# A change to a kernel

A Trainium2 kernel in Tile for eight cores. Each change is traced through the code before it is run; then its result is given, and at the end why.

## The inputs

From the reference program:

~~~python
kernel_name = 'mk_decoder_preln_d1_seqx_r8_5eba38'
~~~

The reference program's inputs, by name, type and shape, before any split over the cores:

~~~text
x: bfloat16 [2, 256, 512]
ctx_4096: bfloat16 [2, 512, 512]
L0_attn_norm_w: bfloat16 [512]
L0_attn_in_proj_w: bfloat16 [18560, 512]
L0_attn_conv_w: bfloat16 [10240, 4]
L0_attn_conv_b: bfloat16 [10240]
L0_attn_dt_bias: bfloat16 [128]
L0_attn_A_log: bfloat16 [128]
L0_attn_Dp: bfloat16 [128]
L0_attn_gnorm_w: bfloat16 [8192]
L0_attn_out_proj_w: bfloat16 [512, 8192]
L0_xattn_x1_scale: bfloat16 [1]
L0_xattn_x1_zp: bfloat16 [1]
L0_xattn_x2_scale: bfloat16 [1]
L0_xattn_x2_zp: bfloat16 [1]
L0_ffn_W: bfloat16 [512, 512]
L0_ffn_b: bfloat16 [512]
L0_ffn_A: bfloat16 [512, 32]
L0_ffn_Bmat: bfloat16 [32, 512]
L0_ffn_LiMEs: bfloat16 [8, 32]
~~~

## The kernel

This version passes the check below.

~~~python
import concourse.bass as bass
import concourse.tile as tile
from concourse import mybir
from concourse.kernels.custom_comms.mesh import tile_mesh_allgather_device, tile_mesh_alltoall_device
AX = ("core_a", "core_b", "hbm")
BF = mybir.dt.bfloat16
F32 = mybir.dt.float32
ACT = mybir.ActivationFunctionType
ALU = mybir.AluOpType
AXX = mybir.AxisListType.X
RG = [list(range(8))]
EPS = 1e-5
MAGIC = 12582912.0
def input_shard_spec():
    return {
        "ctx_4096": ("core_a", None, None),
        "L0_attn_dt_bias": (AX,),
        "L0_attn_A_log": (AX,),
        "L0_attn_Dp": (AX,),
        "L0_attn_gnorm_w": (AX,),
        "L0_attn_out_proj_w": (None, AX),
    }
def kernel(tc, ins, outs):
    nc = tc.nc
    E = mybir.EngineType
    with (
        nc.allow_non_contiguous_dma(reason="small parameter columns"),
        tc.sbuf_pool(name="const", bufs=1) as cp,
        tc.sbuf_pool(name="big", bufs=1) as bp,
        tc.sbuf_pool(name="work", bufs=2) as wk,
        tc.sbuf_pool(name="small", bufs=4) as sm,
        tc.psum_pool(name="psA", bufs=4) as psA,
        tc.psum_pool(name="psO", bufs=4) as psO,
        tc.manual_schedule(engines={E.Activation, E.PE, E.DVE, E.Pool}),
    ):
        body(tc, ins, outs, cp, bp, wk, sm, psA, psO)
def body(tc, ins, outs, cp, bp, wk, sm, psA, psO):
    nc = tc.nc
    V, S, G, PE, SY = nc.vector, nc.scalar, nc.gpsimd, nc.tensor, nc.sync
    out = outs[0]
    xf = ins["x"][:, :, :].rearrange("b t d -> (b t) d")
    inw = ins["L0_attn_in_proj_w"]
    cw = ins["L0_attn_conv_w"]
    cb = ins["L0_attn_conv_b"]
    pid = nc.partition_id()
    def pa(shape, dt=F32):
        return psA.tile(shape, dt, name="pa")
    def po(shape, dt=F32):
        return psO.tile(shape, dt, name="po")
    xr = xf.rearrange("(c p) d -> p c d", p=128)
    x_c = []
    for c in range(4):
        t = bp.tile([128, 512], BF, name=f"x_{c}")
        (SY if c % 2 == 0 else S).dma_start(out=t[:], in_=xr[:, c, :])
        x_c.append(t)
    S.preload_act_table_set("natural_log_exp_and_others")
    wb_n = bp.tile([128, 512], BF, name="wb_n")
    wc_n = bp.tile([128, 512], BF, name="wc_n")
    SY.dma_start(out=wb_n[:], in_=inw[bass.ds(16384 + pid * 128, 128), :])
    SY.dma_start(out=wc_n[:], in_=inw[bass.ds(17408 + pid * 128, 128), :])
    wdt_n = bp.tile([16, 512], BF, name="wdt_n")
    SY.dma_start(out=wdt_n[:], in_=inw[bass.ds(18432 + pid * 16, 16), :])
    whid_n, wgate_n = [], []
    for q in range(4):
        t = bp.tile([128, 2, 512], BF, name=f"whid_{q}")
        SY.dma_start(out=t[:], in_=inw[bass.ds(8192 + pid * 1024 + q * 256, 256), :].rearrange("(a p) d -> p a d", p=128))
        whid_n.append(t)
    for q in range(4):
        t = bp.tile([128, 2, 512], BF, name=f"wgate_{q}")
        SY.dma_start(out=t[:], in_=inw[bass.ds(pid * 1024 + q * 256, 256), :].rearrange("(a p) d -> p a d", p=128))
        wgate_n.append(t)
    qp = cp.tile([128, 4], BF, name="qp")
    for i, n in enumerate(("x1_scale", "x1_zp", "x2_scale", "x2_zp")):
        SY.dma_start(out=qp[:, i:i + 1], in_=ins["L0_xattn_" + n][:].unsqueeze(0).to_broadcast([128, 1]))
    x_own = bp.tile([128, 256], BF, name="x_own")
    for h in range(2):
        SY.dma_start(out=x_own[64 * h:64 * h + 64, :], in_=xf[bass.ds(pid * 64, 64), h * 256:(h + 1) * 256])
    ctx_sb = bp.tile([128, 4, 512], BF, name="ctx_sb")
    SY.dma_start(out=ctx_sb[:], in_=ins["ctx_4096"][:, :, :].rearrange("b (a p) d -> p (b a) d", p=128))
    wo_r = ins["L0_attn_out_proj_w"][:, :].rearrange("(a p) c -> p a c", p=128)
    wo_n = [bp.tile([128, 4, 512], BF, name=f"wo_{q}") for q in range(2)]
    def load_wo(q):
        SY.dma_start(out=wo_n[q][:], in_=wo_r[:, :, q * 512:(q + 1) * 512])
    wf_n = bp.tile([128, 4, 512], BF, name="wf_n")
    fA = bp.tile([128, 4, 32], BF, name="fA")
    fB = cp.tile([128, 512], BF, name="fB")
    fLs = cp.tile([16, 2, 32], BF, name="fLs")
    V.memset(fLs[:], 0.0)
    fbb = cp.tile([128, 256], BF, name="fbb")
    fb8 = cp.tile([16, 8], BF, name="fb8")
    def load_ffn():
        SY.dma_start(out=fA[:], in_=ins["L0_ffn_A"][:, :].rearrange("(a p) r -> p a r", p=128))
        for q in range(2):
            SY.dma_start(out=fLs[8 * q:8 * q + 8, q, :], in_=ins["L0_ffn_LiMEs"][:, :])
        SY.dma_start(out=fb8[:], in_=ins["L0_ffn_b"][0:8].unsqueeze(0).to_broadcast([16, 8]))
        SY.dma_start(out=wf_n[:], in_=ins["L0_ffn_W"][:, :].rearrange("(a p) d -> p a d", p=128))
        for q in range(4):
            SY.dma_start(out=fB[32 * q:32 * q + 32, :], in_=ins["L0_ffn_Bmat"][:, :])
        for h in range(2):
            SY.dma_start(out=fbb[64 * h:64 * h + 64, :],
                         in_=ins["L0_ffn_b"][h * 256:(h + 1) * 256].unsqueeze(0).to_broadcast([64, 256]))
    identf = cp.tile([128, 128], F32, name="identf")
    V.memset(identf[:], 0.0)
    tri = cp.tile([128, 128], BF, name="tri")
    V.memset(tri[:], 1.0)
    ones = cp.tile([128, 128], BF, name="ones")
    V.memset(ones[:], 1.0)
    G.affine_select(out=identf[:], in_=identf[:], compare_op=ALU.not_equal, fill=1.0, base=0,
                    pattern=[[-1, 128]], channel_multiplier=1)
    G.affine_select(out=tri[:], in_=tri[:], compare_op=ALU.is_ge, fill=0.0, base=0,
                    pattern=[[1, 128]], channel_multiplier=-1)
    normw = cp.tile([128, 4], BF, name="normw")
    G.dma_start(out=normw[:], in_=ins["L0_attn_norm_w"][:].rearrange("(a p) -> p a", p=128))
    dtb = cp.tile([128, 16], BF, name="dtb")
    G.dma_start(out=dtb[:], in_=ins["L0_attn_dt_bias"][:].unsqueeze(0).to_broadcast([128, 16]))
    alog = cp.tile([128, 16], BF, name="alog")
    G.dma_start(out=alog[:], in_=ins["L0_attn_A_log"][:].unsqueeze(0).to_broadcast([128, 16]))
    cw2 = cp.tile([128, 20, 4], BF, name="cw2")
    for h in range(2):
        for t in range(2):
            G.dma_start(out=cw2[64 * h:64 * h + 64, 16 + 2 * t:18 + 2 * t, :],
                        in_=cw[bass.ds(8192 + 1024 * t + pid * 128, 128), :].rearrange("(g p) k -> p g k", p=64))
        G.dma_start(out=cw2[64 * h:64 * h + 64, 0:16, :], in_=cw[bass.ds(pid * 1024, 1024), :].rearrange("(g p) k -> p g k", p=64))
    dpc = cp.tile([128, 8], BF, name="dpc")
    for h in range(2):
        G.dma_start(out=dpc[64 * h:64 * h + 64, :],
                    in_=ins["L0_attn_Dp"][:].rearrange("(a two) -> two a", two=2)[h, :].unsqueeze(0).to_broadcast([64, 8]))
    cbc = cp.tile([128, 10], BF, name="cbc")
    G.dma_start(out=cbc[:, 8:9], in_=cb[bass.ds(8192 + pid * 128, 128)].unsqueeze(1))
    G.dma_start(out=cbc[:, 9:10], in_=cb[bass.ds(9216 + pid * 128, 128)].unsqueeze(1))
    G.dma_start(out=cbc[:, 0:8], in_=cb[bass.ds(pid * 1024, 1024)].rearrange("(a p) -> p a", p=128))
    gnw = cp.tile([128, 8], BF, name="gnw")
    G.dma_start(out=gnw[:], in_=ins["L0_attn_gnorm_w"][:].rearrange("(a p) -> p a", p=128))
    ident = cp.tile([128, 128], BF, name="ident")
    V.tensor_copy(ident[:], identf[:])
    usl = cp.tile([128, 128], BF, name="usl")
    V.tensor_tensor(usl[:], ones[:], tri[:], ALU.subtract)
    onec = cp.tile([128, 2], F32, name="onec")
    V.memset(onec[:, 0:1], 1.0)
    epsc = cp.tile([128, 1], F32, name="epsc")
    V.memset(epsc[:], EPS)
    V.memset(onec[:, 1:2], EPS * EPS / (1.0 + EPS))
    xt = []
    for t in range(10):
        z = [bp.tile([128, 2, 260], BF, name=f"xt_{t}_{h}") for h in range(2)]
        for h in range(2):
            G.memset(z[h][64 * h:64 * h + 64, :, 0:3], 0.0)
            G.memset(z[h][64 - 64 * h:128 - 64 * h, :, 0:2], 0.0)
        xt.append(z)
    diag = [None] * 10
    def build_diag(t):
        d = bp.tile([128, 2, 2, 64], BF, name=f"diag_{t}")
        w = cw2[:, 2 * t:2 * t + 2, :]
        for r in range(2):
            rows = slice(64 * r, 64 * r + 64)
            for h in range(2):
                G.tensor_tensor(d[rows, h, :, :], ident[rows, 64 * r:64 * r + 64].unsqueeze(1).to_broadcast([64, 2, 64]),
                                w[rows, h, (h + r) % 2:4:2].unsqueeze(2).to_broadcast([64, 2, 64]), ALU.mult)
        diag[t] = d
    Pm = cp.tile([128, 128], F32, name="Pm")
    hm = cp.tile([128, 2], F32, name="hm")
    V.memset(hm[:], 0.0)
    for h in range(2):
        V.memset(hm[64 * h:64 * h + 64, h:h + 1], 1.0)
    for t in (8, 9, 0, 1, 2, 3, 4, 5, 6, 7):
        build_diag(t)
        if t == 9:
            for h in range(2):
                G.tensor_tensor(Pm[:, 64 * h:64 * h + 64], identf[:, 0:64], identf[:, 64:128], ALU.add)
    xs = {}
    def pad_evac(t, p):
        xs[t] = bp.tile([128, 512], BF, name=f"xs_{t}")
        st = xs[t][:].rearrange("p (b i) -> p b i", b=2)
        S.copy(st, p[:])
        for h in range(2):
            rows, o = slice(64 * h, 64 * h + 64), 64 - 64 * h
            SY.dma_start(out=xt[t][h][rows, :, 3:259], in_=st[rows])
            SY.dma_start(out=xt[t][h][o:o + 64, :, 2:258], in_=st[rows])
    def keep_clock(n, p):
        for _ in range(n):
            PE.matmul(p[:], lhsT=ones[:], rhs=ones[:].unsqueeze(1).to_broadcast([128, 4, 128]), start=True, stop=True)
    def wtrans(name, src0, src1, eng):
        p = pa([128, 2, 4, 128], BF)
        for a, s in enumerate((src0, src1)):
            for k in range(4):
                PE.transpose(p[:, a, k, :], s[:, k * 128:(k + 1) * 128], ident[:])
        d = bp.tile([128, 2, 4, 128], BF, name=name)
        if eng is S:
            S.copy(d[:], p[:])
        else:
            eng.tensor_copy(d[:], p[:])
        return d
    whT = {}
    wgT = {}
    normf = cp.tile([128, 4], F32, name="normf")
    h_c = [bp.tile([128, 512], BF, name=f"h_{c}") for c in range(4)]
    mvs = cp.tile([128, 4, 2], F32, name="mvs")
    rss = cp.tile([128, 4], F32, name="rss")
    def ln_stats(c):
        st = sm.tile([128, 6], F32, name="st")
        V.bn_stats(st[:], x_c[c][:])
        V.bn_aggr(mvs[:, c, :], st[:])
    def ln_scale(c):
        S.activation(rss[:, c:c + 2], mvs[:, c:c + 2, 1], ACT.Ln, bias=onec[:, 1:2])
        S.activation(rss[:, c:c + 2], rss[:, c:c + 2], ACT.Exp, scale=-0.5)
    def ln_apply(c):
        V.tensor_scalar(h_c[c][:], x_c[c][:], mvs[:, c, 0:1], rss[:, c:c + 1], ALU.subtract, ALU.mult)
    ln_stats(0)
    ln_stats(1)
    ln_scale(0)
    ln_stats(2)
    ln_stats(3)
    ln_scale(2)
    for c in range(4):
        ln_apply(c)
    V.tensor_single_scalar(normf[:], normw[:], (1.0 + EPS) ** -0.5, ALU.mult)
    warm = po([128, 512])
    keep_clock(9, warm)
    wbcT = wtrans("wbcT", wb_n[:], wc_n[:], S)
    wdt = bp.tile([128, 4, 16], BF, name="wdt")
    pt = pa([128, 4, 16], BF)
    for k in range(4):
        PE.transpose(pt[:, k, :], wdt_n[:, k * 128:(k + 1) * 128], ident[0:16, 0:16])
    S.copy(wdt[:], pt[:])
    hT = bp.tile([128, 4, 512], BF, name="hT")
    keep_clock(1, warm)
    pts = [pa([128, 512], BF) for _ in range(2)] + [po([128, 512], BF) for _ in range(2)]
    for c in range(4):
        for k in range(4):
            PE.transpose(pts[k][:, c * 128:(c + 1) * 128], h_c[c][:, k * 128:(k + 1) * 128], ident[:])
    for k in range(4):
        if k % 2 == 0:
            V.tensor_scalar(hT[:, k, :], pts[k][:], normf[:, k:k + 1], None, ALU.mult)
        else:
            S.activation(hT[:, k, :], pts[k][:], ACT.Copy, scale=normf[:, k:k + 1])
    whT[0] = wtrans("whT0", whid_n[0][:, 0, :], whid_n[0][:, 1, :], V)
    pdt = po([128, 4, 16])
    for c in range(4):
        for k in range(4):
            PE.matmul(pdt[:, c, :], lhsT=hT[:, k, c * 128:(c + 1) * 128], rhs=wdt[:, k, :],
                      start=(c == 0 and k == 0), stop=(c == 3 and k == 3))
    aneg = cp.tile([128, 16], F32, name="aneg")
    S.activation(aneg[:], alog[:], ACT.Exp)
    zdt = cp.tile([128, 4, 16], F32, name="zdt")
    V.tensor_tensor(zdt[:], pdt[:], dtb[:].unsqueeze(1).to_broadcast([128, 4, 16]), ALU.add)
    tmp = cp.tile([128, 4, 16], F32, name="tmpdt")
    S.activation(tmp[:], zdt[:], ACT.Abs)
    S.activation(tmp[:], tmp[:], ACT.Exp, scale=-1.0)
    S.activation(tmp[:], tmp[:], ACT.Ln, bias=onec[:, 0:1])
    dts = cp.tile([128, 4, 16], F32, name="dts")
    V.scalar_tensor_tensor(dts[:], zdt[:], 0.0, tmp[:], ALU.max, ALU.add)
    av = cp.tile([128, 4, 16], F32, name="av")
    V.scalar_tensor_tensor(av[:], dts[:], -1.0, aneg[:].unsqueeze(1).to_broadcast([128, 4, 16]), ALU.mult, ALU.mult)
    avb = cp.tile([128, 4, 16], BF, name="avb")
    V.tensor_copy(avb[:], av[:])
    def inproj(w):
        p = pa([128, 2, 256])
        for k in range(4):
            PE.matmul(p[:], lhsT=w[:, k, :], rhs=hT[:, k, :], start=(k == 0), stop=(k == 3))
        return p
    for t in range(2):
        pad_evac(8 + t, inproj(wbcT[:, t, :, :]))
    dec = cp.tile([128, 2, 16], BF, name="dec")
    def decay():
        pdec = po([128, 2, 16])
        PE.matmul(pdec[:], lhsT=usl[:], rhs=avb[:].rearrange("p (b c) h -> p b c h", b=2)[:, :, 0, :], start=True, stop=True)
        S.activation(dec[:], pdec[:], ACT.Exp)
        prow = po([16, 2, 128])
        for b in range(2):
            PE.matmul(prow[:, b, :], lhsT=avb[:, 2 * b + 1, :], rhs=tri[:], start=(b == 0), stop=(b == 1))
        S.activation(erow[:], prow[:].rearrange("h b i -> h (b i)"), ACT.Exp)
        SY.dma_start(out=edram[:, :], in_=erow[:])
        for q in range(4):
            SY.dma_start(out=Eq[q][:].rearrange("p h i -> p (h i)"),
                         in_=edram[4 * q:4 * q + 4, :].rearrange("h i -> (h i)").unsqueeze(0).to_broadcast([128, 1024]))
    erow = cp.tile([16, 256], BF, name="erow")
    edram = nc.dram_tensor("edram", [16, 256], BF)
    Eq = [bp.tile([128, 4, 256], BF, name=f"Eq_{q}") for q in range(4)]
    Eo = [Eq[hp // 2][:, 2 * (hp % 2):2 * (hp % 2) + 2, :] for hp in range(8)]
    def build_R(hp):
        R = wk.tile([128, 2, 4, 128], BF, name="R", bufs=3)
        for a in range(2):
            for c in range(4):
                V.tensor_scalar(R[:, a, c, :], tri[:], av[:, c, 2 * hp + a:2 * hp + a + 1], None, ALU.mult)
        return R
    qpf = cp.tile([128, 4], F32, name="qpf")
    rsc = cp.tile([128, 2], F32, name="rsc")
    s12 = cp.tile([128, 1], F32, name="s12")
    is12 = cp.tile([128, 2], F32, name="is12")
    k2 = bp.tile([128, 4, 512], BF, name="k2")
    k2u = bp.tile([128, 4, 512], mybir.dt.uint8, name="k2u")
    def qscalars():
        V.tensor_copy(qpf[:], qp[:])
        V.reciprocal(rsc[:, 0:1], qpf[:, 0:1])
        V.reciprocal(rsc[:, 1:2], qpf[:, 2:3])
        V.tensor_tensor(s12[:], qpf[:, 0:1], qpf[:, 2:3], ALU.mult)
        V.reciprocal(is12[:, 0:1], s12[:])
        V.tensor_tensor(is12[:, 1:2], is12[:, 0:1], is12[:, 0:1], ALU.mult)
        V.tensor_single_scalar(is12[:, 1:2], is12[:, 1:2], EPS, ALU.mult)
    lns1 = cp.tile([128, 1], F32, name="lns1")
    def k2step(k):
        G.tensor_scalar(k2u[:, k, :], ctx_sb[:, k, :], rsc[:, 1:2], qpf[:, 3:4], ALU.mult, ALU.add)
        G.tensor_scalar(k2[:, k, :], k2u[:, k, :], qpf[:, 3:4], None, ALU.subtract)
    gnf = cp.tile([128, 8], F32, name="gnf")
    woT = [bp.tile([128, 512], BF, name=f"woT_{ct}") for ct in range(8)]
    wops = {}
    def wotrans(ct):
        p = po([128, 512], BF)
        for a in range(4):
            PE.transpose(p[:, a * 128:(a + 1) * 128], wo_n[ct // 4][:, a, (ct % 4) * 128:(ct % 4) * 128 + 128], ident[:])
        wops[ct] = p
    def woevac(ct, eng):
        if eng is S:
            S.activation(woT[ct][:], wops[ct][:], ACT.Copy, scale=gnf[:, ct:ct + 1])
        else:
            V.tensor_scalar(woT[ct][:], wops[ct][:], gnf[:, ct:ct + 1], None, ALU.mult)
    def conv_mm(t):
        p = pa([128, 2, 256])
        for q in range(2):
            for h in range(2):
                PE.matmul(p[64 * h:64 * h + 64, :, :], lhsT=diag[t][:, h, q, :], rhs=xt[t][h][:, :, 2 * q:2 * q + 256],
                          start=(q == 0), stop=(q == 1))
        return p
    cbf = cp.tile([128, 10], F32, name="cbf")
    def conv_act(t, p, dst):
        S.activation(dst, p[:].rearrange("p b i -> p (b i)"), ACT.Silu, bias=cbf[:, t:t + 1])
    def ln_local(src):
        st = sm.tile([128, 6], F32, name="st")
        st2 = sm.tile([128, 2, 6], F32, name="st2")
        V.bn_stats(st[:], src)
        V.tensor_tensor(st2[:], st[:].unsqueeze(1).to_broadcast([128, 2, 6]), hm[:].unsqueeze(2).to_broadcast([128, 2, 6]), ALU.mult)
        return st2
    def ln_folded(src, eps, st2, centered, lscale=None, bank=None):
        p = (bank if bank is not None else pa([128, 512]))[:, 0:12]
        PE.matmul(p, lhsT=Pm[:], rhs=st2[:].rearrange("p h f -> p (h f)"), start=True, stop=True)
        mv = sm.tile([128, 3], F32, name="mv")
        V.bn_aggr(mv[:, 0:2], p)
        S.activation(mv[:, 2:3], mv[:, 1:2], ACT.Ln, bias=eps)
        S.activation(mv[:, 2:3], mv[:, 2:3], ACT.Exp, scale=-0.5, **({} if lscale is None else {"bias": lscale}))
        V.tensor_scalar(centered, src, mv[:, 0:1], None, ALU.subtract)
        return mv[:, 2:3]
    base0 = bp.tile([128, 256], F32, name="base0")
    def base_ln(st2):
        xc = bp.tile([128, 256], F32, name="xc")
        r = ln_folded(x_own[:], epsc[:], st2, xc[:])
        V.scalar_tensor_tensor(base0[:], xc[:], r, x_own[:], ALU.mult, ALU.add)
    Es = []
    Rs = [build_R(0), build_R(1)]
    for hp in range(8):
        if hp == 0:
            pad_evac(0, inproj(whT[0][:, 0, :, :]))
            decay()
            whT[1] = wtrans("whT1", whid_n[1][:, 0, :], whid_n[1][:, 1, :], S)
        if hp < 7:
            pad_evac(hp + 1, inproj(whT[(hp + 1) // 2][:, (hp + 1) % 2, :, :]))
        if hp in (2, 3):
            load_wo(hp - 2)
        if hp in (1, 3):
            q = hp // 2 + 2
            whT[q] = wtrans(f"whT{q}", whid_n[q][:, 0, :], whid_n[q][:, 1, :], S)
        elif hp % 2 == 0:
            q = hp // 2
            wgT[q] = wtrans(f"wgT{q}", wgate_n[q][:, 0, :], wgate_n[q][:, 1, :], V)
        if hp >= 6:
            k2step(hp - 6)
        R = Rs[hp]
        e0 = bp.tile([128, 2, 512], BF, name=f"E_{hp}")
        for a in range(2):
            ps = po([128, 512])
            PE.matmul(ps[:], lhsT=usl[:], rhs=R[:, a, :, :], start=True, stop=True)
            S.activation(e0[:, a, :], ps[:], ACT.Exp)
        Es.append(e0)
        if hp < 6:
            Rs.append(build_R(hp + 2))
        if hp == 2:
            qscalars()
            S.activation(lns1[:], rsc[:, 0:1], ACT.Ln)
        if hp == 3:
            V.tensor_copy(gnf[:], gnw[:])
            V.tensor_copy(cbf[:], cbc[:])
            mv_own = ln_local(x_own[:])
        if hp == 5:
            base_ln(mv_own)
    load_ffn()
    bcp = [conv_mm(8), conv_mm(9)]
    fLT = cp.tile([32, 8], BF, name="fLT")
    fAT = cp.tile([32, 4, 128], BF, name="fAT")
    w16 = cp.tile([128, 4, 16], BF, name="w16")
    def al_first():
        pl = pa([32, 4, 128], BF)
        for k in range(4):
            PE.transpose(pl[:, k, :], fA[:, k, :], ident[:])
        S.copy(fAT[:], pl[:])
        pl = pa([32, 8], BF)
        PE.transpose(pl[:], fLs[0:8, 0, :], ident[0:8, 0:8])
        S.copy(fLT[:], pl[:])
    def al_second():
        pal = pa([128, 4, 8])
        for k in range(4):
            PE.matmul(pal[:, k, :], lhsT=fAT[:, k, :], rhs=fLT[:], start=True, stop=True)
        S.copy(w16[:, :, 8:16], pal[:])
    fBh = cp.tile([128, 512], BF, name="fBh")
    b16 = cp.tile([16, 2, 16], F32, name="b16")
    def ffn_consts():
        G.tensor_single_scalar(fBh[:], fB[:], 0.5, ALU.mult)
        G.memset(b16[:], 0.0)
        for q in range(2):
            G.tensor_copy(b16[:, q, 0:8], fb8[:])
    dpf = cp.tile([128, 8], F32, name="dpf")
    V.tensor_copy(dpf[:], dpc[:])
    bct = [bp.tile([128, 512], BF, name=f"bct_{t}") for t in range(2)]
    S.preload_act_table_set("silu_and_others")
    conv_act(8, bcp[0], bct[0][:])
    conv_act(9, bcp[1], bct[1][:])
    for ct in range(4):
        wotrans(ct)
        woevac(ct, V)
    G0 = bp.tile([128, 512], BF, name="G0")
    G1 = bp.tile([128, 256], BF, name="G1")
    def gmat():
        pg0 = pa([128, 4, 128])
        for c in range(4):
            PE.matmul(pg0[:, c, :], lhsT=bct[0][:, c * 128:(c + 1) * 128], rhs=bct[1][:, c * 128:(c + 1) * 128], start=True, stop=True)
        pg1 = pa([128, 2, 128])
        for b in range(2):
            PE.matmul(pg1[:, b, :], lhsT=bct[0][:, b * 256:b * 256 + 128], rhs=bct[1][:, b * 256 + 128:b * 256 + 256], start=True, stop=True)
        V.tensor_tensor(G0[:].rearrange("p (c i) -> p c i", c=4), pg0[:], tri[:].unsqueeze(1).to_broadcast([128, 4, 128]), ALU.mult)
        V.tensor_copy(G1[:].rearrange("p (b i) -> p b i", b=2), pg1[:])
    def mmul(hp):
        V.tensor_tensor(Es[hp][:], Es[hp][:], G0[:].unsqueeze(1).to_broadcast([128, 2, 512]), ALU.mult)
        V.tensor_tensor(Eo[hp], Eo[hp], G1[:].unsqueeze(1).to_broadcast([128, 2, 256]), ALU.mult)
    onek = cp.tile([128, 1], BF, name="onek")
    G.memset(onek[:], 1.0 / 1024.0)
    opb = {}
    hidT, sg, hidt, hdd, yg, sqs = {}, {}, {}, {}, {}, {}
    acc = bp.tile([128, 512], F32, name="acc")
    accb = bp.tile([128, 512], BF, name="accb")
    def squares(j):
        if j == 7:
            sqs[j] = [bp.tile([128, 256], BF, name=f"sq7_{u}") for u in range(2)]
            S.activation(sqs[j][0][:], yg[j][:, 0:256], ACT.Square)
            V.tensor_tensor(sqs[j][1][:], yg[j][:, 256:512], yg[j][:, 256:512], ALU.mult)
            return
        sqs[j] = wk.tile([128, 512], BF, name="sq")
        S.activation(sqs[j][:], yg[j][:], ACT.Square)
        if j == 1:
            G.tensor_tensor(acc[:], sqs[0][:], sqs[1][:], ALU.add)
        elif 1 < j < 6:
            G.tensor_tensor((accb if j == 5 else acc)[:], acc[:], sqs[j][:], ALU.add)
    def outproj(ct, banks=range(4)):
        for q in banks:
            if ct == 0:
                opb[q] = po([128, 2, 256])
            for r in range(2):
                for h in range(2):
                    PE.matmul(opb[q][64 * h:64 * h + 64, r, :],
                              lhsT=yg[ct][:, (2 * q + r) * 64:(2 * q + r) * 64 + 64],
                              rhs=woT[ct][:, h * 256:h * 256 + 256],
                              start=(ct == 0 and r == 0), stop=(ct == 7 and r == 1))
    for i in range(10):
        if i < 8:
            hidT[i] = wk.tile([128, 512], BF, name="hidT", bufs=3)
            conv_act(i, conv_mm(i), hidT[i][:])
            p = inproj(wgT[i // 2][:, i % 2, :, :])
            sg[i] = wk.tile([128, 512], BF, name="sg", bufs=3)
            S.activation(sg[i][:], p[:].rearrange("p b i -> p (b i)"), ACT.Silu)
            if i == 0:
                gmat()
                mmul(0)
            if i in (0, 1):
                for ct in (4 + 2 * i, 5 + 2 * i):
                    wotrans(ct)
                    woevac(ct, S if ct % 2 == 0 else V)
            if i in (2, 3):
                k2step(i)
            if i == 3:
                al_first()
            if i == 4:
                al_second()
                ffn_consts()
            if i == 7:
                S.preload_act_table_set("natural_log_exp_and_others")
            pt = pa([128, 4, 2, 64], BF)
            for c in range(4):
                PE.transpose(pt[:, c, :, :], hidT[i][:, c * 128:(c + 1) * 128], ident[:])
            hidt[i] = wk.tile([128, 4, 2, 64], BF, name="hidt")
            V.tensor_tensor(hidt[i][:], pt[:], dts[:, :, 2 * i:2 * i + 2].unsqueeze(3).to_broadcast([128, 4, 2, 64]), ALU.mult)
            hdd[i] = wk.tile([128, 2, 2, 64], BF, name="hdd")
            G.tensor_tensor(hdd[i][:], hidt[i][:].rearrange("p (b c) a d -> p b c a d", b=2)[:, :, 0, :, :],
                            dec[:, :, 2 * i:2 * i + 2].unsqueeze(3).to_broadcast([128, 2, 2, 64]), ALU.mult)
            if i < 7:
                mmul(i + 1)
        if i >= 2:
            squares(i - 2)
        if 1 <= i <= 8:
            j = i - 1
            py = pa([128, 4, 128])
            for c in range(4):
                b, cc = c // 2, c % 2
                for a in range(2):
                    PE.matmul(py[64 * a:64 * a + 64, c, :], lhsT=hidt[j][:, c, a, :],
                              rhs=Es[j][:, a, c * 128:(c + 1) * 128], start=(c == 0), stop=False)
                if cc:
                    for a in range(2):
                        PE.matmul(py[64 * a:64 * a + 64, c, :], lhsT=hdd[j][:, b, a, :],
                                  rhs=Eo[j][:, a, b * 128:(b + 1) * 128], start=False, stop=(c == 3))
            yg[j] = xs[j]
            for u in ((slice(0, 512),) if j < 7 else (slice(0, 256), slice(256, 512))):
                V.scalar_tensor_tensor(yg[j][:, u], hidT[j][:, u], dpf[:, j:j + 1], py[:].rearrange("p c i -> p (c i)")[:, u], ALU.mult, ALU.add)
                V.tensor_tensor(yg[j][:, u], yg[j][:, u], sg[j][:, u], ALU.mult)
        if 2 <= i < 9:
            outproj(i - 2)
    pss = pa([128, 8])
    outproj(7, (0, 1))
    for q in (sqs[6], accb):
        for r in range(8):
            for h in range(2):
                PE.matmul(pss[64 * h:64 * h + 64, r:r + 1], lhsT=q[:, r * 64:r * 64 + 64], rhs=onek[:],
                          start=(r == 0 and q is sqs[6]), stop=False)
    outproj(7, (2, 3))
    for r in range(8):
        for h in range(2):
            PE.matmul(pss[64 * h:64 * h + 64, r:r + 1], lhsT=sqs[7][r // 4][:, (r % 4) * 64:(r % 4) * 64 + 64], rhs=onek[:],
                      start=False, stop=(r == 7))
    rr = cp.tile([128, 8, 1], F32, name="rr")
    rra = cp.tile([128, 8, 1], F32, name="rra")
    send = [bp.tile([128, 8, 128], BF, name=f"send_{i}") for i in range(2)]
    recv = [bp.tile([128, 8, 128], BF, name=f"recv_{i}") for i in range(2)]
    with tc.collective(replica_groups=RG, shared_outs=[rra[:]] + [t[:] for t in recv], sems=3) as cc:
        for q in (0, 1, 2, 3):
            for i in range(2):
                if (q, i) == (3, 1):
                    rrf = rr[:].rearrange("p r f -> p (r f)")
                    S.activation(rrf, pss[:], ACT.Ln, bias=epsc[:])
                    S.activation(rrf, rrf, ACT.Exp, scale=-0.5)
                o = opb[q][:, :, 128 * i:128 * i + 128]
                if q % 2 == 0:
                    V.tensor_copy(send[i][:, 2 * q:2 * q + 2, :], o)
                else:
                    S.copy(send[i][:, 2 * q:2 * q + 2, :], o)
        inc = [cc.remote_dma_broadcast_einops(o[:], t[:], remote_sem=cc.sems[i], rearrange="R P S F -> S P R F")
               for i, (o, t) in enumerate(((recv[0], send[0]), (rra, rr), (recv[1], send[1])))]
        for i, o in enumerate((recv[0], rra, recv[1])):
            cc.wait_inc(cc.sems[i], inc[i], acquire=[o[:]])
    px = pa([128, 256])
    PE.matmul(px[:], lhsT=identf[:], rhs=base0[:], start=True, stop=False)
    wfT = bp.tile([128, 4, 512], BF, name="wfT")
    for k in range(4):
        p = pa([128, 512], BF)
        for a in range(4):
            PE.transpose(p[:, a * 128:(a + 1) * 128], wf_n[:, a, k * 128:(k + 1) * 128], ident[:])
        if k % 2 == 0:
            V.tensor_copy(wfT[:, k, :], p[:])
        else:
            S.copy(wfT[:, k, :], p[:])
    lnp = pa([128, 512])
    dg = [whT[0][:, q // 4, q % 4, :] for q in range(8)]
    for q in range(8):
        if q % 4 < 3:
            V.tensor_scalar(dg[q], ident[:], rra[:, q, :], None, ALU.mult)
        else:
            S.activation(dg[q], ident[:], ACT.Copy, scale=rra[:, q, :])
    for i in range(2):
        for q in range(8):
            PE.matmul(px[:, 128 * i:128 * i + 128], lhsT=dg[q], rhs=recv[i][:, q, :], start=False, stop=(i == 1 and q == 7))
    keep_clock(2, lnp)
    st2 = ln_local(px[:])
    V.tensor_copy(w16[:, :, 0:8], wfT[:, :, 0:8])
    x2s = bp.tile([128, 256], F32, name="x2s")
    S.activation(x2s[:], px[:], ACT.Copy, scale=is12[:, 0:1])
    q1f = bp.tile([128, 256], F32, name="q1f")
    xs = ln_folded(px[:], epsc[:], st2, q1f[:], lns1[:], lnp)
    q1u = bp.tile([128, 256], mybir.dt.uint8, name="q1u")
    V.tensor_scalar(q1u[:], q1f[:], xs, qpf[:, 1:2], ALU.mult, ALU.add)
    q1 = bp.tile([128, 256], BF, name="q1")
    V.tensor_scalar(q1[:], q1u[:], qpf[:, 1:2], None, ALU.subtract)
    def transp(src, name, n):
        d = bp.tile([128, 2, 128], BF, name=name)
        bank = pa([128, 512])
        keep_clock(n, bank)
        p = bank[:].bitcast(BF)[:, 0:256].rearrange("p (j t) -> p j t", j=2)
        for j in range(2):
            PE.transpose(p[:, j, :], src[:, j * 128:(j + 1) * 128], ident[:])
        V.tensor_copy(d[:], p)
        return d
    def folded_mm(p, lT, rhs, first=True):
        for k in range(4):
            h, j = k // 2, k % 2
            for o in range(2):
                PE.matmul(p[64 * o:64 * o + 64, :], lhsT=lT[:, j, h * 64:h * 64 + 64], rhs=rhs[:, k, o * 256:o * 256 + 256],
                          start=(first and k == 0), stop=(k == 3))
    pat2 = po([128, 256])
    PE.matmul(pat2[:], lhsT=identf[:], rhs=x2s[:], start=True, stop=False)
    q1T, lnp = transp(q1, "q1T", 3), pa([128, 512])
    keep_clock(1, lnp)
    folded_mm(pat2, q1T, k2, False)
    y3f = bp.tile([128, 256], F32, name="y3f")
    keep_clock(3, lnp)
    r = ln_folded(pat2[:], is12[:, 1:2], ln_local(pat2[:]), y3f[:], bank=lnp)
    y3 = bp.tile([128, 256], BF, name="y3")
    V.tensor_scalar(y3[:], y3f[:], r, None, ALU.mult)
    y3T = transp(y3, "y3T", 4)
    p16 = pa([16, 2, 16])
    pz = pa([128, 64])
    pm = pa([2, 130])
    mx = sm.tile([128, 2], F32, name="mx")
    V.memset(pm[:, 128:129], 1e-6)
    for q in range(2):
        for k in range(4):
            h, j = k // 2, k % 2
            PE.matmul(p16[:, q, :], lhsT=y3T[:, j, h * 64:h * 64 + 64].rearrange("p (a s t) -> p a s t", s=2, t=2)[:, :, q, 1],
                      rhs=w16[:, k, :], start=(k == 0), stop=(k == 3))
    for k in range(4):
        h, j = k // 2, k % 2
        for g in range(4):
            PE.matmul(pz[32 * g:32 * g + 32, :], lhsT=fA[:, k, :], rhs=y3T[:, j, h * 64:h * 64 + 64], start=(k == 0), stop=(k == 3))
    ssend = bp.tile([16, 32], F32, name="ssend")
    zsend = bp.tile([128, 64], F32, name="zsend")
    bsend = bp.tile([128, 256], BF, name="bsend")
    sall = bp.tile([128, 2, 2, 8], F32, name="sall")
    zall = bp.tile([128, 8, 64], F32, name="zall")
    zc = bp.tile([128, 2, 64], F32, name="zc")
    ball = bp.tile([128, 8, 256], BF, name="ball")
    x3b = bp.tile([128, 256], F32, name="x3b")
    with tc.collective(replica_groups=RG, shared_outs=[sall[:], zall[:], ball[:]], sems=3) as cc:
        V.tensor_tensor(ssend[:].rearrange("p (s f) -> p s f", s=2), p16[:], b16[:], ALU.add)
        S.copy(zsend[:], pz[:])
        S.preload_act_table_set("exp_and_others")
        i0 = cc.remote_dma_broadcast_einops(sall[:].rearrange("p s t e -> p (s t e)"), ssend[:], remote_sem=cc.sems[0],
                                            repeat="R p f -> S (R p) f")
        i1 = cc.remote_dma_broadcast_einops(zall[:], zsend[:], remote_sem=cc.sems[1], repeat="R p f -> S p R f")
        V.scalar_tensor_tensor(x3b[:], pat2[:], s12[:], fbb[:], ALU.mult, ALU.add)
        cc.wait_inc(cc.sems[0], i0, acquire=[sall[:]])
        ph = pa([128, 256])
        folded_mm(ph, y3T, wfT)
        V.tensor_reduce(mx[:], sall[:].rearrange("p s t e -> p t s e"), mybir.AxisListType.XY, ALU.max, apply_absolute_value=True)
        V.tensor_tensor(bsend[:], ph[:], x3b[:], ALU.add)
        i2 = cc.remote_dma_broadcast_einops(ball[:], bsend[:], remote_sem=cc.sems[2], repeat="R p f -> S p R f")
        cc.wait_inc(cc.sems[1], i1, acquire=[zall[:]])
        cc.wait_inc(cc.sems[2], i2, acquire=[ball[:]])
    PE.transpose(pm[:, 0:128], mx[:], identf[:])
    mg = sm.tile([2, 1], F32, name="mg")
    V.tensor_reduce(mg[:], pm[:, 0:129], AXX, ALU.max)
    bank = pa([128, 512])
    keep_clock(2, bank)
    pb = bank[:, 0:2]
    PE.matmul(pb, lhsT=mg[:].to_broadcast([2, 128]), rhs=identf[0:2, 0:2], start=True, stop=True)
    wbank = pa([128, 512])
    keep_clock(4, wbank)
    for g in range(4):
        G.tensor_copy(zc[32 * g:32 * g + 32, :, :], zall[32 * g:32 * g + 32, 2 * g:2 * g + 2, :])
    fins = []
    for q in range(4):
        pd = po([128, 512])
        for h in range(2):
            for r in range(2):
                PE.matmul(pd[64 * r:64 * r + 64, h * 256:h * 256 + 256], lhsT=ident[:, 64 * h:64 * h + 64],
                          rhs=ball[:, 2 * q + r, :], start=(h == 0), stop=False)
        fins.append(pd)
    keep_clock(2, wbank)
    sc2 = sm.tile([128, 2], F32, name="sc2")
    V.reciprocal(sc2[:], pb)
    lg = bp.tile([128, 2, 16], F32, name="lg")
    lt = bp.tile([128, 2, 8], F32, name="lt")
    V.tensor_scalar(lt[:], sall[:, :, 1, :], sc2[:, 1:2], None, ALU.mult)
    V.scalar_tensor_tensor(lg[:, :, 0:8], sall[:, :, 0, :], sc2[:, 0:1], lt[:], ALU.mult, ALU.add)
    for q in range(2):
        V.max(lg[:, q, 8:16], lg[:, q, 0:8])
    ex = bp.tile([128, 2, 10], F32, name="ex")
    V.tensor_tensor(ex[:], lg[:, :, 0:10], lg[:, :, 8:9].to_broadcast([128, 2, 10]), ALU.subtract)
    S.activation(ex[:], ex[:], ACT.Exp, scale=0.5)
    se = sm.tile([128, 2], F32, name="se")
    V.tensor_reduce(se[:], ex[:, :, 0:8], AXX, ALU.add)
    dp = bp.tile([128, 2, 8], F32, name="dp")
    V.tensor_tensor(dp[:], ex[:, :, 0:8], ex[:, :, 9:10].to_broadcast([128, 2, 8]), ALU.subtract)
    rse = sm.tile([128, 2], F32, name="rse")
    V.reciprocal(rse[:], se[:])
    th = bp.tile([128, 2, 8], F32, name="th")
    for q in range(2):
        S.activation(th[:, q, :], dp[:, q, :], ACT.Tanh, scale=rse[:, q:q + 1])
    V.scalar_tensor_tensor(dp[:], th[:], 1.0, ex[:, :, 0:8], ALU.add, ALU.mult)
    su = sm.tile([128, 2], F32, name="su")
    V.tensor_reduce(su[:], dp[:], AXX, ALU.add)
    V.scalar_tensor_tensor(su[:], se[:], 2e-9, su[:], ALU.mult, ALU.add)
    V.reciprocal(su[:], su[:])
    wb = bp.tile([128, 16], BF, name="wb")
    V.tensor_tensor(wb[:].rearrange("p (s e) -> p s e", s=2), dp[:], su[:].unsqueeze(2).to_broadcast([128, 2, 8]), ALU.mult)
    pw = wbank[0:16, :].bitcast(BF)[:, 0:128]
    PE.transpose(pw, wb[:], ident[:])
    wT = bp.tile([16, 128], BF, name="wT")
    V.tensor_copy(wT[:], pw)
    bank = pa([128, 512])
    keep_clock(1, bank)
    ppm = bank[:, 0:64].rearrange("p (s q) -> p s q", s=2)
    for q in range(2):
        for g in range(4):
            PE.matmul(ppm[32 * g:32 * g + 32, q, :], lhsT=fLs[:, q, :], rhs=wT[:, 32 * g:32 * g + 32], start=(q == 0), stop=(q == 1))
    zp = bp.tile([128, 2, 64], BF, name="zp")
    V.tensor_tensor(zp[:].rearrange("p r (a s t) -> p (r a) s t", s=2, t=2),
                    zc[:].rearrange("p r (a s t) -> p (r a) s t", s=2, t=2),
                    ppm.rearrange("p s q -> p q s").unsqueeze(3).to_broadcast([128, 32, 2, 2]), ALU.mult)
    keep_clock(1, pa([128, 512]))
    outr = out[:, :, :].rearrange("b t d -> (b t) d")
    for r in range(2):
        for q in range(4):
            PE.matmul(fins[q][64 * r:64 * r + 64, :], lhsT=zp[32 * q:32 * q + 32, r, :], rhs=fBh[32 * q:32 * q + 32, :],
                      start=False, stop=True)
    for q in range(4):
        fin = bp.tile([128, 512], BF, name=f"fin_{q}")
        S.copy(fin[:, 0:288], fins[q][:, 0:288])
        V.tensor_copy(fin[:, 288:512], fins[q][:, 288:512])
        (S if q == 3 else SY).dma_start(out=outr[q * 128:(q + 1) * 128, :], in_=fin[:])
~~~

## The check

Each version is built for the chip and then run in the instruction-level simulator with its race detector on. The run must end, and the outputs must be finite and agree with the reference within bounds. A version can fail by a data race, a semaphore race, a deadlock, NaN or inf, wrong values, a read of memory that it has not written, or a refusal by the build. The simulator fills memory that was never written with NaN and refuses most reads of bytes that still belong to an earlier tile. Tile gives a tile its slot at its first write; tiles of one tag take their slots in the order in which the code first writes them, while other ready work may be reordered; a deadlock over slots is found when the kernel is built.

## Change 1, to the kernel above

~~~diff
--- before.py
+++ after.py
@@ -357,7 +357,7 @@
             load_wo(hp - 2)
         if hp in (1, 3):
             q = hp // 2 + 2
-            whT[q] = wtrans(f"whT{q}", whid_n[q][:, 0, :], whid_n[q][:, 1, :], S)
+            whT[q] = wtrans(f"whT{q}", whid_n[q][:, 0, :], whid_n[q][:, 1, :], V if hp == 3 else S)
         elif hp % 2 == 0:
             q = hp // 2
             wgT[q] = wtrans(f"wgT{q}", wgate_n[q][:, 0, :], wgate_n[q][:, 1, :], V)
@@ -488,8 +488,6 @@
             hdd[i] = wk.tile([128, 2, 2, 64], BF, name="hdd")
             G.tensor_tensor(hdd[i][:], hidt[i][:].rearrange("p (b c) a d -> p b c a d", b=2)[:, :, 0, :, :],
                             dec[:, :, 2 * i:2 * i + 2].unsqueeze(3).to_broadcast([128, 2, 2, 64]), ALU.mult)
-            if i < 7:
-                mmul(i + 1)
         if i >= 2:
             squares(i - 2)
         if 1 <= i <= 8:
@@ -508,6 +506,8 @@
             for u in ((slice(0, 512),) if j < 7 else (slice(0, 256), slice(256, 512))):
                 V.scalar_tensor_tensor(yg[j][:, u], hidT[j][:, u], dpf[:, j:j + 1], py[:].rearrange("p c i -> p (c i)")[:, u], ALU.mult, ALU.add)
                 V.tensor_tensor(yg[j][:, u], yg[j][:, u], sg[j][:, u], ALU.mult)
+        if i < 7:
+            mmul(i + 1)
         if 2 <= i < 9:
             outproj(i - 2)
     pss = pa([128, 8])
@@ -638,11 +638,12 @@
         i2 = cc.remote_dma_broadcast_einops(ball[:], bsend[:], remote_sem=cc.sems[2], repeat="R p f -> S p R f")
         cc.wait_inc(cc.sems[1], i1, acquire=[zall[:]])
         cc.wait_inc(cc.sems[2], i2, acquire=[ball[:]])
+    bank = pa([128, 512])
+    keep_clock(3, bank)
     PE.transpose(pm[:, 0:128], mx[:], identf[:])
     mg = sm.tile([2, 1], F32, name="mg")
     V.tensor_reduce(mg[:], pm[:, 0:129], AXX, ALU.max)
-    bank = pa([128, 512])
-    keep_clock(2, bank)
+    keep_clock(1, bank)
     pb = bank[:, 0:2]
     PE.matmul(pb, lhsT=mg[:].to_broadcast([2, 128]), rhs=identf[0:2, 0:2], start=True, stop=True)
     wbank = pa([128, 512])
@@ -650,13 +651,14 @@
     for g in range(4):
         G.tensor_copy(zc[32 * g:32 * g + 32, :, :], zall[32 * g:32 * g + 32, 2 * g:2 * g + 2, :])
     fins = []
-    for q in range(4):
-        pd = po([128, 512])
-        for h in range(2):
-            for r in range(2):
-                PE.matmul(pd[64 * r:64 * r + 64, h * 256:h * 256 + 256], lhsT=ident[:, 64 * h:64 * h + 64],
-                          rhs=ball[:, 2 * q + r, :], start=(h == 0), stop=False)
-        fins.append(pd)
+    for w in range(2):
+        pair = [po([128, 2, 256]) for _ in range(2)]
+        for u in range(2):
+            for h in range(2):
+                for r in range(2):
+                    PE.matmul(pair[h][64 * r:64 * r + 64, u, :], lhsT=ident[:, 64 * h:64 * h + 64],
+                              rhs=ball[:, 4 * w + 2 * u + r, :], start=(u == 0), stop=False)
+        fins.append(pair)
     keep_clock(2, wbank)
     sc2 = sm.tile([128, 2], F32, name="sc2")
     V.reciprocal(sc2[:], pb)
@@ -701,12 +703,15 @@
                     ppm.rearrange("p s q -> p q s").unsqueeze(3).to_broadcast([128, 32, 2, 2]), ALU.mult)
     keep_clock(1, pa([128, 512]))
     outr = out[:, :, :].rearrange("b t d -> (b t) d")
-    for r in range(2):
-        for q in range(4):
-            PE.matmul(fins[q][64 * r:64 * r + 64, :], lhsT=zp[32 * q:32 * q + 32, r, :], rhs=fBh[32 * q:32 * q + 32, :],
-                      start=False, stop=True)
+    for u in range(2):
+        for h in range(2):
+            for r in range(2):
+                for q in range(4):
+                    if q % 2 == u:
+                        PE.matmul(fins[q // 2][h][64 * r:64 * r + 64, u, :], lhsT=zp[32 * q:32 * q + 32, r, :],
+                                  rhs=fBh[32 * q:32 * q + 32, h * 256:h * 256 + 256], start=False, stop=(u == 1))
     for q in range(4):
         fin = bp.tile([128, 512], BF, name=f"fin_{q}")
-        S.copy(fin[:, 0:288], fins[q][:, 0:288])
-        V.tensor_copy(fin[:, 288:512], fins[q][:, 288:512])
+        S.copy(fin[:, 0:256], fins[q // 2][0][:, q % 2, :])
+        V.tensor_copy(fin[:, 256:512], fins[q // 2][1][:, q % 2, :])
         (S if q == 3 else SY).dma_start(out=outr[q * 128:(q + 1) * 128, :], in_=fin[:])
~~~

### Trace

1. The diff, in order.
 - Loop `hp`: the evacuation of `whT3` goes from S to V (tag `pa`, tile `whT3`).
 - Loop `i`: `mmul(i + 1)` moves from after `hdd` to after the `yg` writes (V order; `Es`, `Eo`, `G0`, `G1`).
 - After the second collective: `bank = pa(...)` and three clock matmuls now precede the transpose into `pm`; one clock matmul follows the reduce into `mg`.
 - `fins`: four `po` tiles `[128, 2, 256]`, indexed by `[q // 2][h]`, in place of four `[128, 512]` tiles indexed by `q`.
 - Final accumulation: sixteen matmuls of 256 columns instead of eight of 512; `stop=(u == 1)`.
 - Evacuation: S takes columns 0:256 from bank h=0, V takes 256:512 from bank h=1.

2. `whT3` evacuation. `wtrans` takes `eng.tensor_copy(d[:], p[:])` for V. The source is a bf16 PSUM tile and the destination bf16 SBUF; VectorE may read PSUM in any dtype. `whT[3]` is first read by `inproj` at hp=5, since (hp+1)//2 = 3 there. V at hp=3 waits only on PE transposes of `whid_n[3]`, and PE does not need V's later work to issue those. This closes.

3. Does any `py` now read `Es` before its mask product? `py` at trip i reads `Es[i-1]` and `Eo[i-1]`.
 - i=0: `mmul(0)` sits inside the first block; `mmul(1)` comes at the end.
 - i=1: `py` reads `Es[0]`, done; then `mmul(2)`.
 - i=5: `py` reads `Es[4]`, written by `mmul(4)` at the end of trip 3; then `mmul(6)`.
 - i=6: `mmul(7)` comes last. i=7 makes none. i=8 reads `Es[7]`.
 Every write precedes its read in code order, so Tile sees the same read-after-write edges.

4. Can V's new order close a cycle? At trip i, V runs `hidt[i]`, then `yg[i-1]`, then `mmul(i+1)`. `yg[i-1]` waits on `py`, which waits on `hidt[i-1]`, `hdd[i-1]` and `Es[i-1]`, all from an earlier V position or from G work fed by one. `mmul` allocates nothing, so the slot order of `hidt`, `hdd`, `hidT` and `sg` is unchanged. No loop of waits appears.

5. Can the early `bank` deadlock over `pa` slots? The tag has 4 slots. `pm` is first written by `V.memset(pm[:, 128:129], 1e-6)`, then come `p16`, `pz` and `ph`; `pm` stays live until the reduce into `mg`. If slots rotated strictly, `bank` would ask for `pm`'s slot, while PE must pass `keep_clock(3, bank)` before it can transpose into `pm`: a deadlock.
 The printed passing code decides this. `px = pa([128, 256])` is written, then four `p` tiles of the `wfT` loop follow, while `px` still accumulates afterwards on the same PE. Strict rotation would give the fourth `p` the slot of `px` and stop PE. So a slot comes from those that are free.
 For `bank`, `p16` is released by the `ssend` add, `pz` by `S.copy(zsend[:], pz[:])`, `ph` by the `bsend` add. All of these stand earlier in code and need nothing from the new matmuls. With `pm` live, up to three slots become free.

6. Contents of `bank`. Three matmuls fill it, then one more, each with `start=True`; then `pb` writes columns 0:2 with `start=True` and is read by `V.reciprocal(sc2[:], pb)`. `wbank` is taken next, then the `ppm` bank and one scratch tile. Live at most: `bank`, `wbank`, the `ppm` bank and the scratch, within four.

7. The fill of `fins`. Four `po` tiles of 2 x 256 x 4 = 2048 bytes are one bank each, four slots in all. `opb` and `pat2` have their last readers earlier (the `send` copies and `x3b`), so the slots come free.
 For w=0: u=0 writes columns 0:256 from `ball[:, r, :]` with `start=True`. h=0, r=0 clears quadrants 0-1 of that bank and r=1 clears quadrants 2-3. u=1 writes columns 256:512 from `ball[:, 2 + r, :]` with `start=False`: its bits are clear, so it overwrites. For w=1, u=1, r=1 the index is 4+2+1 = 7, the last. With q = 2w+u this equals the old `2 * q + r`, and `ident[:, 64*h:...]` still selects half h.

8. The final accumulation. u=0 runs q=0 and 2, u=1 runs q=1 and 3. The target `fins[q // 2][h][64*r:..., u, :]` takes `zp[32*q:..., r, :]` against `fBh[32*q:..., h*256:...]`: shapes [32, 64] and [32, 256] to [64, 256]. All bits are set by the fill, so it adds. The sixteen matmuls cover every (q, r, h) once. The stop falls on u=1, the last write in each bank half.

9. Is there a bank conflict inside TensorE? Before, bank q got its final sums only from row tile 32q. Now the bank `fins[0][0]` gets q=0 (row tile 0) and q=1 (row tile 32). The Trainium skill's PSUM page states that different row tiles must not access one bank at the same time and that software must keep them apart; Tile gives TensorE pairs queue order only.
 The issue order for u=0 is: h0 r0 q0, h0 r0 q2, h0 r1 q0, h0 r1 q2, then the same for h1. Then u=1 begins with h0 r0 q1.
 Neighbouring matmuls go to different banks: q0 to `fins[0][h]`, q2 to `fins[1][h]`. The pair sharing `fins[0][0]` partitions 0-63 is the 1st and the 9th. Between them the 5th, h1 r0 q0, uses the same rows 0-31 and columns 0-63 of the array as the 1st.

10. Does that keep the 9th behind the 1st? The Trainium skill's TensorE page has matmuls start and end in program order. The 5th needs the array tile that the 1st streams through, so it follows the 1st's 256 columns, and the 9th starts after the 5th. While the 9th writes `fins[0][0]`, the matmuls still in flight are h=1, writing `fins[0][1]` and `fins[1][1]`. The 13th (h1 r0 q1) waits in turn for the 9th's array tile. So the banks are disjoint whenever row tiles overlap. A detector that flags any two row tiles in one bank without regard to this order would object; the printed lines do not settle how it judges.

11. Evacuation. S reads `fins[q // 2][0]`, V reads `fins[q // 2][1]`: different banks, so the two engines cannot collide. Each read follows all writes to its tile in code order, and Tile tracks dependences across engines per bank, so S waits for the u=1 write as well. Columns 0:256 and 256:512 fill `fin` completely before the DMA.

12. Weighing. Indices, flags, slots and waits hold. The riskiest new access is the u=1 matmul into a bank that another row tile wrote; `for u in range(2)` outside `for h in range(2)` puts eight matmuls and a reuse of the same array tile between the two. A pass is forecast, with a PSUM bank conflict as the main alternative.

Verdict before the run: it passes the check (chance of passing: 66 in 100).

### Result

The version failed with a data race.

~~~text
concourse.bass_interp.WorkerRaceCondition: Worker process crashed during simulation: 1 (exit code 1), 2 (exit code 1), 3 (exit code 1), 4 (exit code 1), 6 (exit code 1), 7 (exit code 1), 8 (exit code 1)
Worker 1 raised bass_rust.PsumBankConflict: PSUM bank conflict (core 0): PE WRITE(po_1700) and the earlier PE WRITE(po_1700) both use PSUM bank 6, partitions 0-31, and nothing orders them: the earlier instruction is PE instruction #1461 and engine PE is only synchronized with PE instructions through #1457. PSUM collision: two Tensor Engine matmuls from different row tiles (stationary operands at SBUF partitions 0 and 32, tiling mode 32x64) write the same PSUM bank quadrant (partitions 0-63 and 0-63) without ordering. The PE array runs different row tiles of one tiling mode concurrently; on trn [cut]
Prior Instruction I-1766 :  PE Matmult out=[dt.float32@po_1700_set:[[512, 64], [1, 256]]] in=[dt.bfloat16@fBh_857_set:[[512, 32], [1, 256]], dt.bfloat16@zp_1762_set:[[128, 32], [1, 64]]] start_tensor_calc=False stop_tensor_calc=False tile_size=(32, 64) tile_position=(0, 0) ldweights=False  layer=timed_kernel
Current Instruction I-1774 :  PE Matmult out=[dt.float32@po_1700_set+256:[[512, 64], [1, 256]]] in=[dt.bfloat16@fBh_857_set+16384:[[512, 32], [1, 256]], dt.bfloat16@zp_1762_set+4096:[[128, 32], [1, 64]]] start_tensor_calc=False stop_tensor_calc=True tile_size=(32, 64) tile_position=(32, 0) ldweights=False  layer=timed_kernel
Prior Instruction Traceback:
File "kernel.py", line 36, in kernel
body(tc, ins, outs, cp, bp, wk, sm, psA, psO)
File "kernel.py", line 711, in body
PE.matmul(fins[q // 2][h][64 * r:64 * r + 64, u, :], lhsT=zp[32 * q:32 * q + 32, r, :],
~~~

## Trying a fix

Step 9 names the pair: I-1766 (1st, row tile 0) and I-1774 (9th, row tile 32) both write po_1700, bank 6; step 10's ordering does not satisfy the check. Each bank needs one row tile: 64-row operands, zero outside 32*q, supply it and keep the h split.

~~~diff
--- before.py
+++ after.py
@@ -651,4 +651,5 @@
     for g in range(4):
         G.tensor_copy(zc[32 * g:32 * g + 32, :, :], zall[32 * g:32 * g + 32, 2 * g:2 * g + 2, :])
+    G.memset(q1T[:], 0.0)
     fins = []
     for w in range(2):
@@ -698,8 +699,10 @@
         for g in range(4):
             PE.matmul(ppm[32 * g:32 * g + 32, q, :], lhsT=fLs[:, q, :], rhs=wT[:, 32 * g:32 * g + 32], start=(q == 0), stop=(q == 1))
-    zp = bp.tile([128, 2, 64], BF, name="zp")
-    V.tensor_tensor(zp[:].rearrange("p r (a s t) -> p (r a) s t", s=2, t=2),
-                    zc[:].rearrange("p r (a s t) -> p (r a) s t", s=2, t=2),
-                    ppm.rearrange("p s q -> p q s").unsqueeze(3).to_broadcast([128, 32, 2, 2]), ALU.mult)
+    zp = q1T
+    for q in range(4):
+        rows = slice(32 * q, 32 * q + 32)
+        V.tensor_tensor(zp[rows, q % 2, :].rearrange("p (a s t) -> p a s t", s=2, t=2),
+                        zc[rows, :, :].rearrange("p r (a s t) -> p (r a) s t", s=2, t=2),
+                        ppm[rows, :, :].rearrange("p s q -> p q s").unsqueeze(3).to_broadcast([32, 32, 2, 2]), ALU.mult)
     keep_clock(1, pa([128, 512]))
     outr = out[:, :, :].rearrange("b t d -> (b t) d")
@@ -709,6 +712,7 @@
                 for q in range(4):
                     if q % 2 == u:
-                        PE.matmul(fins[q // 2][h][64 * r:64 * r + 64, u, :], lhsT=zp[32 * q:32 * q + 32, r, :],
-                                  rhs=fBh[32 * q:32 * q + 32, h * 256:h * 256 + 256], start=False, stop=(u == 1))
+                        w = q // 2
+                        PE.matmul(fins[w][h][64 * r:64 * r + 64, u, :], lhsT=zp[64 * w:64 * w + 64, u, 64 * r:64 * r + 64],
+                                  rhs=fBh[64 * w:64 * w + 64, h * 256:h * 256 + 256], start=False, stop=(u == 1))
     for q in range(4):
         fin = bp.tile([128, 512], BF, name=f"fin_{q}")
~~~

Banks fins[0][h] now see only row tile 0 and fins[1][h] only row tile 64. The zero rows meet finite fBh rows and add nothing. Reusing q1T, whose last readers precede, adds no SBUF, and all its bytes are written before the matmuls. New risks are the 64x64 tiling mode after the 128-row fill and four partition-strip products; a fault behind the first is possible. A pass is likely. Chance of passing: 86 in 100.

The patched version passed the check.

The run confirms that one row tile per bank in the final sums removes the conflict, with values in bounds; the patched version was not run on a chip. The patch cures the fault and keeps the h split. It gives up the single `zp` product for four and spends half of each operand's rows on zeros. "fins[1][h] only row tile 64" leaves out the fill, whose 128-row operands start at partition 0 and are of another tiling mode. "Each bank needs one row tile" is too strict: two row tiles that software orders may share a bank.

## Why change 1 failed

The rule comes from the message and the Trainium skill's PSUM page: different row tiles may not write one bank at the same time, and software must order them. Between different row tiles of one tiling mode, queue order is not such an order, and for matmuls that write one tile, with no other engine's access between them, Tile adds no other.

Before the change, `fins[q]` protected these lines: bank q got its final sums from row tile 32q alone.

Whether a chip would collide is unclear: the fifth matmul reuses the first's array tile, but nothing printed settles that this holds the ninth until the first's writes have landed.

The trace in hindsight. Step 9 found the exact pair and the rule; step 10 then dismissed it: "So the banks are disjoint whenever row tiles overlap." It assumed that the fifth matmul's reuse of an array tile orders the ninth's PSUM writes behind the first's. Program order was already there and did not satisfy the check. The PSUM page asks for synchronization by software, and the printed loop has none. `fins[q // 2][h]` against `zp[32 * q:32 * q + 32, r, :]` showed two row tiles per bank before the run.

Step 12 counts "eight matmuls" between the pair; there are seven. Its "waits hold" rests on step 10 and falls with it.

Step 8's stop on the last write "in each bank half" holds for the two partition halves; of the two column halves only u=1 gets one, harmlessly on a chip, where setting `last_mm` has no observable effect.

To carry over. When an edit regroups small-K matmuls into shared PSUM tiles, list the `lhsT` start partition of every writer of each bank. Writes from two row tiles of one tiling mode into one bank quadrant, with nothing but queue order and a reused array tile between them, are reported as a conflict.
